# A change to a kernel

A Trainium2 kernel in raw Bass. Each change is traced through the code before it is run; then its result is given, and at the end why.

## The inputs

The reference program's inputs, by name, type and shape:

~~~text
x: float32 [128, 64, 128]
adj: int32 [128, 64, 64]
L0_gnn_W: float32 [128, 128]
L0_gnn_a: float32 [256, 1]
L0_ffn_Wg: float32 [8, 128]
L0_ffn_bg: float32 [8]
L0_ffn_W1: float32 [8, 512, 128]
L0_ffn_b1: float32 [8, 512]
L0_ffn_W2: float32 [8, 128, 512]
L0_ffn_b2: float32 [8, 128]
L1_gnn_weight: float32 [3, 128, 128]
L1_gnn_w_ih: float32 [384, 128]
L1_gnn_w_hh: float32 [384, 128]
L1_gnn_b_ih: float32 [384]
L1_gnn_b_hh: float32 [384]
L1_ffn_gate_w: float32 [128, 16]
L1_ffn_gate_b: float32 [16]
L1_ffn_w1: float32 [16, 128, 256]
L1_ffn_w2: float32 [16, 128, 256]
L1_ffn_w3: float32 [16, 256, 128]
~~~

## The kernel

This version passes the check below. Parts that the changes do not touch are left out, as marked.

~~~python
import concourse.bass as bass
from concourse import mybir
from contextlib import ExitStack
F32 = mybir.dt.float32
BF16 = mybir.dt.bfloat16
I32 = mybir.dt.int32
U32 = mybir.dt.uint32
ALU = mybir.AluOpType
ACT = mybir.ActivationFunctionType
AX = mybir.AxisListType
P = 128
GRAPHS, N, D = 128, 64, 128
TOKENS = GRAPHS * N
NT = TOKENS // P
G = 4
NG = NT // G
GN = G * P
PAIR = 2
UNROLL = 8
TURN = 4
# ... lines 21 to 24 left out
HELD = 4
FLIGHTS = 2 * UNROLL
DOUBLE = 2 * P
# ... lines 28 to 34 stand in the diff
E0, H0 = 8, 512
E1, H1 = 16, 256
TOPK = 2
LAYERS = 3
REGION = TOKENS + P
ROW = D + 1
class Steps:
    def __init__(self, sem, names):
        self.sem, self.names = sem, names.split()
    def upto(self, name, s):
        return s * len(self.names) + (self.names.index(name) + 1)
def wait(eng, steps, name, s):
    if type(s) is int and s < 0:
        return
    eng.wait_ge(steps.sem, steps.upto(name, s))
def alone(eng, c):
    eng.nop(nofuse=True)
# ... lines 52 to 69 left out
def program(nc, x, adj, gat_w, gat_wT, gat_a2, gate0_w, gate0_b, w1, b1, w2, b2,
            gnn_wT, w_ihT, w_hhT, b_ih, b_hh, gate1_w, gate1_b, w12, w3, out):
    with ExitStack() as ctx:
# ... lines 73 to 76 left out
        c.queue0 = nc.dram_tensor("queue0", (E0 * (REGION + P), ROW), F32, kind="Internal").ap()
# ... lines 78 to 80 left out
        c.x = sb("x_res", [P, NT, D])
        c.ident = sb("ident", [P, P])
        c.before = sb("before", [P, P], BF16)
# ... lines 84 to 86 left out
        c.carry = sb("carry", [P, E1])
# ... lines 88 to 108 left out
        c.landed = [[ctx.enter_context(nc.semaphore(f"landed{b}_{q}")) for q in range(SPREAD)] for b in range(TURN)]
# ... lines 110 to 116 left out
        c.rows = [sb(f"rows{q}", [P, TOPK, G, ROW]) for q in range(TURN)]
        c.slots = [sb(f"slots{q}", [P, TOPK, G], U32) for q in range(TURN)]
# ... lines 119 to 190 left out
    m.stats = sb(name + "_stats", [P, G, 6])
# ... lines 192 to 195 left out
    m.shift = sb(name + "_shift", [P, G])
# ... lines 197 to 204 left out
        last = v.bn_stats(m.stats[:, t, :], c.x[:, at.s * G + t, :])
    last.then_inc(V.sem, 1)
def statistics_2(v, c, m, V, at):
    wait(v, V, "stats", at.s)
    alone(v, c)
    for t in range(G):
        last = v.bn_aggr(m.mv[:, t, :], m.stats[:, t, :])
    last.then_inc(V.sem, 1)
def statistics_3(v, c, m, V, Gs, at):
    wait(v, V, "agg", at.s)
    wait(v, Gs, "shift", at.back(1))
    v.tensor_scalar(m.minus_mean[:], m.mv[:, :, 0], -1.0, None, ALU.mult)
    v.tensor_scalar(m.vare[:], m.mv[:, :, 1], EPS, None, ALU.add).then_inc(V.sem, 1)
def rstd_and_shift(pool, c, m, V, Gs, A, at):
    wait(pool, V, "vare", at.s)
    wait(pool, A, "normed", at.back(1))
    pool.tensor_tensor(m.rstd[:], m.vare[:], c.half_neg[:], ALU.pow).then_inc(Gs.sem, 1)
    wait(pool, Gs, "rstd", at.s)
    pool.tensor_tensor(m.shift[:], m.minus_mean[:], m.rstd[:], ALU.mult).then_inc(Gs.sem, 1)
def normalise(act, c, m, Gs, A, dst, at):
    wait(act, Gs, "shift", at.s)
    for t in range(G):
        last = act.activation(dst[:, t, 0:D], c.x[:, at.s * G + t, :], ACT.Identity,
                              bias=m.shift[:, t:t + 1], scale=m.rstd[:, t:t + 1])
# ... lines 229 to 238 left out
def route_best(v, c, r, V, at, experts_n):
    s, b = at.s, at.b
    wait(v, V, "scores", s)
    alone(v, c)
    for t in range(G):
        last = v.max(r.top[b][:, t, :], r.score[:, t, 0:experts_n])
# ... lines 245 to 248 left out
        last = v.max_index(r.where[:, t, :], r.top[b][:, t, :], r.score[:, t, 0:experts_n])
# ... lines 250 to 264 left out
def route_ranks(v, c, r, V, Q, at, experts_n):
    s, b = at.s, at.b
    carry = c.carry[:, 0:experts_n]
    wait(v, Q, "ranked", s)
    wait(v, V, "carried", at.back(1))
    v.tensor_tensor(r.rank[:], r.ps_rank[:, 0:G * experts_n].rearrange("p (t e) -> p t e", t=G),
                    carry[:, None, :].to_broadcast([P, G, experts_n]), ALU.add).then_inc(V.sem, 1)
    wait(v, V, "ranked", s)
    v.tensor_tensor(carry, r.ps_rank[:, G * experts_n:(G + 1) * experts_n], carry, ALU.add).then_inc(V.sem, 1)
    for k in range(TOPK):
        v.tensor_tensor(r.pick[k][:], r.hot[k][b][:], r.rank[:], ALU.mult).then_inc(r.picked, 1)
def route_slots(v, c, r, V, A, at):
# ... lines 277 to 281 left out
    v.tensor_copy(c.slots[s % TURN][:], r.slotf[:]).then_inc(V.sem, 1)
# ... lines 283 to 294 left out
def route_tensor(pe, c, r, V, VR, Q, at, experts_n):
    wait(pe, V, "both", at.s)
    wait(pe, VR, "carried", at.back(1))
# ... lines 298 to 305 left out
    r.score = sb(prefix + "score", [P, G, experts_n])
# ... lines 307 to 320 left out
    for one, before in zip(c.landed[q], c.landed_before[q]):
# ... lines 322 to 325 left out
def queue_rows(pool, c, queue, q, first=0, last=TOPK * G):
    for m in range(first, last):
        k, t = divmod(m, G)
        pool.indirect_dma_start(
            out=queue, out_offset=bass.IndirectOffsetOnAxis(ap=c.slots[q][:, k, t:t + 1], axis=0),
            in_=c.rows[q][:, k, t, :], in_offset=None).then_inc(c.landed[q][m % SPREAD], 16)
# ... lines 332 to 334 left out
    def sem(name):
        return ctx.enter_context(nc.semaphore(prefix + name))
# ... lines 337 to 407 left out
def table_of_rest_1(v, c, b, experts_n):
    v.tensor_copy(c.carry_i[0:1, 0:experts_n], c.carry[0:1, 0:experts_n]).then_inc(b.carry_made, 1)
# ... lines 410 to 444 left out
def load_pairs(nc, sp, c, queue, layer, experts_n, s):
    rows = nc.values_load_multi_w_load_instructions(
# ... lines 447 to 450 left out
def load_pair(sp, c, queue, layer, s, rows):
    for t in range(PAIR):
        sp.dma_start(c.xq[s % HELD][:, t, :], queue[bass.ds(rows[t], P), :]).then_inc(c.arrived[s % HELD], 16)
def begin_experts(nc, sp, c, b, queue, layer, experts_n, last):
    write_table(sp, c, b, 0, KNOWN // PACK)
    sp.wait_ge(b.written, 16 * 2)
    for q in range(TURN):
        wait_landed(sp, c, q, (last - q) // TURN + 1)
    for s in range(0, HELD, 2):
        first, second = load_pairs(nc, sp, c, queue, layer, experts_n, s)
# ... lines 461 to 472 left out
class TokenTables:
# ... lines 474 to 476 left out
        def sem(name):
            return c.semaphore("tt_" + name)
        n = self.n = experts_n
        self.batches = DOUBLES // FOUR
# ... lines 481 to 494 left out
        self.rows = sb("rows", [1, DOUBLES], I32)
# ... lines 496 to 517 left out
    def doubles_1(self, v, c):
        self.sum_counts(v, c, 0, DOUBLE.bit_length() - 1)
        v.tensor_tensor_scan(self.upto[:, 1:], self.unit[:], self.count[:], 0.0, ALU.mult, ALU.add)
        v.drain()
    def doubles_2(self, v, c):
        n = self.n
        v.tensor_tensor(self.open[:], self.upto[:], self.taken[:], ALU.subtract)
        v.tensor_tensor(self.base[:, 0:n], self.taken[:, 1:], self.upto[:, 0:n], ALU.subtract)
        v.drain()
        v.scalar_tensor_tensor(out=self.base[:, 0:n], in0=self.base[:, 0:n], scalar=float(DOUBLE),
                               in1=c.region[0:1, 0:n], op0=ALU.mult, op1=ALU.add)
        passed = self.passed[:, 0:FOUR, :]
        v.tensor_tensor(passed, self.open[:, None, 1:].to_broadcast([1, FOUR, n]),
                        bc(c.iota_single[0:1, 0:FOUR], n), ALU.is_le)
        v.scalar_tensor_tensor(out=self.taken[:], in0=self.taken[:], scalar=float(FOUR), in1=self.upto[:],
                               op0=ALU.add, op1=ALU.min)
        v.drain()
    def doubles_3(self, v, c, batch):
        n = self.n
        passed, weighed, row = self.passed[:, 0:FOUR, :], self.weighed[:, 0:FOUR, 0:n - 1], self.row[:, 0:FOUR]
        at = slice(batch * FOUR, (batch + 1) * FOUR)
        v.tensor_tensor(self.delta[:, 0:n - 1], self.base[:, 1:n], self.base[:, 0:n - 1], ALU.subtract)
        v.tensor_reduce(self.expert[:, 0:FOUR], passed, AX.X, ALU.add)
        v.drain()
        v.tensor_tensor(weighed, passed[:, :, 0:n - 1], self.delta[:, None, 0:n - 1].to_broadcast([1, FOUR, n - 1]),
                        ALU.mult)
        v.tensor_tensor(self.expert[:, 0:FOUR], self.expert[:, 0:FOUR], c.digit[0:1, :], ALU.mult)
        v.drain()
        v.tensor_reduce(row, weighed, AX.X, ALU.add)
        with self.exact():
            v.tensor_reduce(self.words[:, batch:batch + 1], self.expert[:, 0:FOUR], AX.X, ALU.add)
        v.drain()
        v.scalar_tensor_tensor(out=self.rows[:, at], in0=row, scalar=self.base[:, 0:1], in1=c.step_double[0:1, :],
                               op0=ALU.add, op1=ALU.add).then_inc(self.made, 1)
    def singles_1(self, v, c):
        n = self.n
        v.tensor_copy(c.carry_i[0:1, 0:n], c.carry[0:1, 0:n]).then_inc(self.carry_made, 1)
# ... lines 555 to 597 left out
class TileExperts:
    def __init__(self, nc, eng, tables):
        self.nc, self.eng, self.tables, self.words = nc, eng, tables, {}
    def __call__(self, slot, t):
        tables, tile = self.tables, slot.p if slot.double else (slot.p - DOUBLES) * PAIR + t
        key = (slot.double, tile // FOUR)
        if key not in self.words:
            if slot.double:
                self.eng.wait_ge(tables.made, tile // FOUR + 1)
            else:
                self.eng.wait_ge(tables.singles_made, 1)
# ... lines 609 to 613 left out
def gat_and_experts(nc, c, x, adj, gat_w, gat_wT, gat_a2, gate_w, gate_b, weights, small_weights, up_b, down_b):
    with ExitStack() as ctx:
# ... lines 616 to 619 left out
        def sem(name):
            return c.semaphore("a_" + name)
        def norm(name):
            m = Shared()
            m.stats, m.mv = sb(name + "_stats", [P, G, 6]), sb(name + "_mv", [P, G, 2])
            m.log, m.rstd, m.shift = (sb(name + n, [P, G]) for n in ("_log", "_rstd", "_shift"))
            return m
# ... lines 627 to 633 stand in the diff
        wT_sb = sb("wT", [D, D])
        a2_sb = sb("a2", [D, 2])
        wa_wide = [sb(f"wa{k}_wide", [D, N]) for k in range(2)]
        ident_b = sb("ident_b", [P, P], BF16)
        gw_sb = sb("gw", [D, E0])
        gb_sb = sb("gb", [P, E0])
        adj_sb = sb("adj", [P, NT, N], I32)
        neg = [sb(f"neg{b}", [P, G, N], BF16) for b in range(2)]
        norm1, norm2 = norm("norm1"), norm("norm2")
        xn = sb("xn", [P, G, D])
        xnT = sb("xnT", [P, GN])
# ... lines 645 to 647 left out
        pbd = sb("pbd", [P, G, P])
        rinv = sb("rinv", [P, G])
        pT = sb("pT", [P, GN])
# ... lines 651 to 654 left out
        rT = sb("rT", [P, GN])
        score = sb("score", [P, G, E0])
# ... lines 657 to 659 left out
        both = sb("both", [P, G + 1, E0], BF16)
        rank = sb("rank", [P, G, E0])
        pick = sb("pick", [P, TOPK, G, E0])
        slots, rows, xq = c.slots, c.rows, c.xq
# ... lines 664 to 668 left out
        ps_x, ps_y = (pb(name, [P, 512])[:, 0:DOUBLE] for name in ("ps_x", "ps_y"))
        ps_up = [pb(f"ps_up{b}", [P, 512]) for b in range(2)]
        ps_t = pb("ps_t", [P, GN])
# ... lines 672 to 679 stand in the diff
        loaded, next_loaded = sem("weights_loaded"), sem("next_weights_loaded")
        small_loaded, product_made = sem("small_weights_loaded"), sem("product_made")
        arrived = [sem(f"arrived{b}") for b in range(TURN)]
# ... lines 683 to 688 left out
        before = [[0] * UNROLL, c.sent_before[:]]
        sent_of = [16 * (pairs // UNROLL + (k < pairs % UNROLL)) for k in range(UNROLL)]
        VN1, VN2 = (Steps(sem(f"v_norm{k}"), "stats agg shift") for k in (1, 2))
        VM = Steps(sem("v_mask"), "neg")
        VA = Steps(sem("v_attend"), "lrelu max centred")
        VU = Steps(sem("v_update"), "rinv z xz x1")
        VS = Steps(sem("v_scores"), "scores ids top where hot both")
        VK = Steps(sem("v_ranks"), "ranked carried pick slots")
# ... lines 697 to 703 stand in the diff
            for kind, s in (("x", T), ("p", T), ("r", T - 1)):
                if 0 <= s < NG:
                    turn_of[kind, s] = len(turn_of)
        def group(s):
            return s if 0 <= s < NG else None
        def slot_of(p):
            return Slot(p) if 0 <= p < pairs else None
        def stages(T, j):
            p = FOUR * T + j - FIRST_SLOT
# ... lines 713 to 715 left out
        def _(sp):
            def load(s):
                sp.dma_start(c.x[:, s * G:(s + 1) * G, :],
                             x[s * GN:(s + 1) * GN, :].rearrange("(t p) d -> p t d", p=P)).then_inc(arrived[s % TURN], 16)
                sp.dma_start(adj_sb[:, s * G:(s + 1) * G, :],
                             adj[s * GN:(s + 1) * GN, :].rearrange("(t p) d -> p t d", p=P)).then_inc(arrived[s % TURN], 16)
# ... lines 722 to 726 left out
            for s in range(2, NG):
                load(s)
                sp.wait_ge(arrived[(s - 2) % TURN], 32 * ((s - 2) // TURN + 1))
# ... lines 730 to 738 left out
            for p in range(pairs):
                slot = Slot(p)
                if slot.double and p % FOUR == 0:
                    batch = p // FOUR
                    sp.wait_ge(tables.made, batch + 1)
                    for s in range(0 if batch == 0 else batch + 2, batch + 3):
                        wait_landed(sp, c, s % TURN, s // TURN + 1)
                    starts = values(tables.rows, p, FOUR, E0 * REGION - DOUBLE)
                if p == DOUBLES:
                    sp.wait_ge(tables.padded, 16 * (E0 + 1))
                    sp.wait_ge(tables.singles_made, 1)
# ... lines 750 to 763 left out
                if p == DOUBLES - 1:
                    sp.wait_ge(tables.carry_made, 1)
                    for one in range(E0):
                        pad_one(nc, sp, c, tables, c.queue0, one)
            sp.wait_ge(tables.real_made, 1)
            more = [sp.value_load(tables.real[0:1, tile:tile + 1], min_val=1, max_val=2) for tile in range(FLIGHTS)]
            for tile in range(FLIGHTS):
                k, t = divmod(tile, PAIR)
                sp.wait_ge(sent[t][k], more[tile] * 16 + (before[t][k] + 16 * (DOUBLES // UNROLL)))
                alone(sp, c)
            for at in (At(0, 0), At(0, 1)):
                load_group(sp, c, adj, at)
            for t in range(PAIR):
                for k in range(UNROLL):
                    sp.wait_ge(sent[t][k], before[t][k] + sent_of[k])
# ... lines 779 to 790 stand in the diff
                for t in range(PAIR):
                    pool.indirect_dma_start(
                        out=c.result0, out_offset=bass.IndirectOffsetOnAxis(ap=ids[slot.k][:, t, :].bitcast(U32), axis=0),
# ... lines 794 to 805 stand in the diff
            v.memset(eps[:], EPS)
            for b in range(2):
                v.memset(h[b][:, :, D:D + 1], 1.0)
# ... lines 809 to 811 left out
            tables.begin(v)
            v.memset(pbd[:], 0.0).then_inc(fixed, 1)
            v.wait_ge(c.constants_made, 1)
            v.tensor_copy(ident_b[:], c.ident[:])
            v.tensor_copy(c.carry[:], c.region[:, 0:E1]).then_inc(fixed, 1)
# ... lines 817 to 821 left out
            def stats(m, V, s):
                for t in range(G):
                    last = v.bn_stats(m.stats[:, t, :], c.x[:, s * G + t, :])
                last.then_inc(V.sem, 1)
            def aggregate(m, V, s):
                wait(v, V, "stats", s)
                alone(v, c)
                for t in range(G):
                    last = v.bn_aggr(m.mv[:, t, :], m.stats[:, t, :])
                last.then_inc(V.sem, 1)
            def shift(m, V, A, s):
                wait(v, A, "rstd", s)
                v.scalar_tensor_tensor(out=m.shift[:], in0=m.mv[:, :, 0], scalar=-1.0, in1=m.rstd[:],
                                       op0=ALU.mult, op1=ALU.mult).then_inc(V.sem, 1)
            def stats_1(s):
                v.wait_ge(arrived[s % TURN], 32 * (s // TURN + 1))
                alone(v, c)
                stats(norm1, VN1, s)
            def mask(s):
                wait(v, QX, "s", s - 2)
                v.tensor_scalar(neg[s % 2][:], adj_sb[:, s * G:(s + 1) * G, :], 0.0, NEG, ALU.is_le,
                                ALU.mult).then_inc(VM.sem, 1)
            def attend(s):
                wait(v, AE, "e", s)
                v.scalar_tensor_tensor(out=e[:], in0=e[:], scalar=0.2, in1=e[:], op0=ALU.mult,
                                       op1=ALU.max).then_inc(VA.sem, 1)
                wait(v, VA, "lrelu", s)
                v.tensor_reduce(rowmax[:], e[:], AX.X, ALU.max).then_inc(VA.sem, 1)
                wait(v, VA, "max", s)
                v.tensor_tensor(e[:], e[:], bc(rowmax[:], N), ALU.subtract).then_inc(VA.sem, 1)
            def mixed(s):
                wait(v, QA, "mixed", s)
                v.reciprocal(halves(rinv[:].unsqueeze(2)), half_o[:, :, :, D:D + 1]).then_inc(VU.sem, 1)
                wait(v, VU, "rinv", s)
                wait(v, AZ, "elu", s - 1)
                v.tensor_tensor(halves(z[:]), half_o[:, :, :, 0:D], halves(bc(rinv[:], D)), ALU.mult).then_inc(VU.sem, 1)
            def update(s):
                xs = c.x[:, s * G:(s + 1) * G, :]
                wait(v, VU, "z", s)
                v.scalar_tensor_tensor(out=xz[:], in0=z[:], scalar=-1.0, in1=xs, op0=ALU.max, op1=ALU.add).then_inc(VU.sem, 1)
                wait(v, VU, "xz", s)
                wait(v, AZ, "elu", s)
# ... lines 864 to 870 stand in the diff
                wait(v, VS, "scores", s)
                alone(v, c)
                for t in range(G):
                    last = v.max(top[:, t, :], score[:, t, :])
                last.then_inc(VS.sem, 1)
                wait(v, VS, "top", s)
                alone(v, c)
                for t in range(G):
                    last = v.max_index(where[:, t, :], top[:, t, :], score[:, t, :])
                last.then_inc(VS.sem, 1)
                v.tensor_tensor(c.gap[:, s * G:(s + 1) * G], top[:, :, 1], top[:, :, 0], ALU.subtract)
                wait(v, VS, "where", s)
                v.tensor_tensor(hot[:], c.iota_e[:, None, None, 0:E0].to_broadcast([P, TOPK, G, E0]),
                                bc(where[:, :, 0:TOPK].rearrange("p t k -> p k t"), E0), ALU.is_equal).then_inc(VS.sem, 1)
# ... lines 885 to 891 stand in the diff
                                carry[:, None, :].to_broadcast([P, G, E0]), ALU.add).then_inc(VK.sem, 1)
                wait(v, VK, "ranked", s)
                v.tensor_tensor(carry, ranks_ps[:, G * E0:(G + 1) * E0], carry, ALU.add).then_inc(VK.sem, 1)
                v.tensor_tensor(pick[:], hot[:], rank[:, None, :, :].to_broadcast([P, TOPK, G, E0]),
                                ALU.mult).then_inc(VK.sem, 1)
                wait(v, VK, "pick", s)
                with nc.allow_low_precision(reason="one term of each sum is not zero, a whole number"):
                    v.tensor_reduce(slots[s % TURN][:], pick[:], AX.X, ALU.add).then_inc(VK.sem, 1)
# ... lines 900 to 943 left out
            stats_1(0)
            aggregate(norm1, VN1, 0)
            copy_products()
            mask(0)
            shift(norm1, VN1, AN1, 0)
# ... lines 949 to 954 stand in the diff
                if now:
                    begin(now)
                rest(at_up, at_down)
                if before_g is not None:
                    update(before_g)
                if T == NG + 2:
                    tables.singles_1(v, c)
                now, at_up, at_down = stages(T, 1)
                if g is not None:
                    attend(g)
                if now:
                    begin(now)
                if two_back is not None:
                    place(two_back)
                rest(at_up, at_down)
# ... lines 970 to 975 stand in the diff
                if before_g is not None:
                    shift(norm2, VN2, AN2, before_g)
                if now:
                    begin(now)
                if next_g is not None:
                    stats_1(next_g)
                    aggregate(norm1, VN1, next_g)
                rest(at_up, at_down)
                if next_g is not None:
                    mask(next_g)
# ... lines 986 to 993 stand in the diff
                if g is not None:
                    mixed(g)
# ... lines 996 to 1005 stand in the diff
                    v.tensor_scalar(c.den[:], c.gap[:], 1.0, None, ALU.add)
                    v.drain()
# ... lines 1008 to 1011 left out
        def _(act):
            expert_of = TileExperts(nc, act, tables)
# ... lines 1014 to 1017 left out
            def inverse_std(m, V, A, s):
                wait(act, V, "agg", s)
                act.activation(m.log[:], m.mv[:, :, 1], ACT.Ln, bias=eps[:]).then_inc(A.sem, 1)
                wait(act, A, "log", s)
                act.activation(m.rstd[:], m.log[:], ACT.Exp, scale=-0.5).then_inc(A.sem, 1)
# ... lines 1023 to 1027 left out
            def normalise_1(s):
                wait(act, VN1, "shift", s)
                if s:
                    act.wait_ge(turned, turn_of["x", s - 1] + 1)
                alone(act, c)
                normalise_to(xn, norm1, s).then_inc(AN1.sem, 1)
            def normalise_2(s):
                wait(act, VN2, "shift", s)
                if s >= TURN:
                    wait_landed(act, c, s % TURN, s // TURN)
                alone(act, c)
                normalise_to(rows[s % TURN][:, 0, :, :], norm2, s).then_inc(AN2.sem, 1)
            def copy_turned(kind, s, dst):
                act.wait_ge(turned, turn_of[kind, s] + 1)
                act.activation(dst[:], ps_t[:], ACT.Copy).then_inc(turned_out, 1)
            def copy_rows(s):
                wait(act, AN2, "normed", s)
                act.activation(rows[s % TURN][:, 1, :, 0:D], rows[s % TURN][:, 0, :, 0:D], ACT.Copy).then_inc(AC.sem, 1)
            def copy_e(s):
                wait(act, QX, "s", s)
                act.activation(e[:], ps_s[:, 0:G * N].rearrange("p (t n) -> p t n", t=G), ACT.Copy).then_inc(AE.sem, 1)
            def copy_h(s):
                wait(act, QX, "h", s)
                wait(act, QA, "mixed", s - 2)
                act.activation(h[s % 2][:, :, 0:D], ps_h.rearrange("p (t d) -> p t d", t=G), ACT.Copy,
                               bias=-1.0).then_inc(AH.sem, 1)
            def exps(s):
                wait(act, VA, "centred", s)
                if s:
                    act.wait_ge(turned, turn_of["p", s - 1] + 1)
                alone(act, c)
                for q in range(2):
                    cells = slice(q * N, (q + 1) * N)
                    last = act.activation(pbd[cells, :, q * N:(q + 1) * N], e[cells, :, :], ACT.Exp)
                last.then_inc(AA.sem, 1)
            def elus(s):
                wait(act, VU, "z", s)
                wait(act, VU, "x1", s - 1)
                act.activation(elu[:], z[:], ACT.Exp, bias=1.0).then_inc(AZ.sem, 1)
# ... lines 1067 to 1078 left out
                                          ACT.Relu, bias=up_b[:, bass.ds(expert_of(slot, 0) * chunks + q, 1)])
                last.then_inc(hT_act, 1)
            inverse_std(norm1, VN1, AN1, 0)
# ... lines 1082 to 1087 stand in the diff
                if now:
                    turn_out(now)
                if at_up:
                    relu(at_up)
                now, at_up, _ = stages(T, 1)
                if g is not None:
                    copy_e(g)
                if now:
                    turn_out(now)
                if g is not None:
                    copy_h(g)
# ... lines 1099 to 1128 left out
                if T == NG + 1:
# ... lines 1130 to 1132 left out
                    wait(act, VS, "both", NG - 1)
                    act.activation(c.gap[:], c.gap[:], ACT.Exp).then_inc(c.prob_step, 1)
        @block.tensor
        def _(pe):
            expert_of = TileExperts(nc, pe, tables)
# ... lines 1138 to 1141 left out
            def turn_in(kind, s, tile):
                pe.wait_ge(turned_out, turn_of[kind, s])
                for t in range(G):
                    last = pe.transpose(ps_t[:, t * P:(t + 1) * P], tile[:, t, :], c.ident[:])
# ... lines 1146 to 1164 stand in the diff
                    pe.matmul(ps_s[q * N:(q + 1) * N, 0:G * N], wa_wide[1][:],
                              xnT[:].rearrange("p (t q n) -> p t q n", t=G, q=2)[:, :, q, :], start=True, stop=False)
                for q in range(2):
                    for t in range(G):
                        pe.matmul(ps_s[q * N:(q + 1) * N, t * N:(t + 1) * N],
# ... lines 1170 to 1178 stand in the diff
                                     c.ones[:], both[:, u:u + 1, :].to_broadcast([P, G - u, E0]),
                                     start=False, stop=(u == G - 1))
                last.then_inc(QK.sem, 1)
# ... lines 1182 to 1188 stand in the diff
                last.then_inc(QA.sem, 1)
            def expert_slot(now, at_up, at_down):
                if now:
# ... lines 1192 to 1217 left out
                if at_down:
# ... lines 1219 to 1221 left out
                    for t in range(PAIR):
                        for q in range(chunks):
                            first = q * DOUBLE + t * P if at_down.double else t * wide + q * P
                            last = pe.matmul(ps_y[:, t * D:(t + 1) * D], hT[at_down.b][:, first:first + P],
                                             down[:, bass.ds(expert_of(at_down, t) * wide + q * P, P)],
                                             start=(q == 0), stop=(q == chunks - 1))
# ... lines 1228 to 1233 stand in the diff
                if two_back is not None:
                    score_rows(two_back)
                expert_slot(*stages(T, 0))
                if g is not None:
                    project(g)
                if two_back is not None:
                    rank_rows(two_back)
                expert_slot(*stages(T, 1))
                if g is not None:
                    wait(pe, AA, "exp", g)
                    turn_in("p", g, pbd)
                expert_slot(*stages(T, 2))
                if g is not None:
                    mix(g)
                if before_g is not None:
                    wait(pe, AN2, "normed", before_g)
                    turn_in("r", before_g, rows[before_g % TURN][:, 0, :, 0:D])
                if T == NG + 1:
                    pe.wait_ge(small_loaded, 16 * len(small_weights))
                    pe.wait_ge(turned_out, len(turn_of))
                    wait(pe, VK, "carried", NG - 1)
# ... lines 1255 to 1265 left out
def gru_and_routing(nc, c, adj, weights, table):
    pairs, layers = NG // 2, LAYERS
    with ExitStack() as ctx:
# ... lines 1269 to 1272 left out
        def sem(name):
            return c.semaphore("g_" + name)
# ... lines 1275 to 1279 left out
        xn = [sb(f"xn{b}", [P, G, D]) for b in two]
# ... lines 1281 to 1287 left out
        rT = sb("rT", [P, GN])
# ... lines 1289 to 1301 left out
        VR = Steps(sem("v_run"), "reset cand diff scaled state")
        VH = Steps(sem("v_head"), "add0 x2")
        VN = Steps(sem("v_head_norm"), "stats agg vare")
        VE = Steps(sem("v_edges"), "edges")
        QH, AH, GH = Steps(sem("q_head"), "turned"), Steps(sem("a_head"), "state"), Steps(sem("g_head"), "rstd shift")
        AN = Steps(sem("a_head_norm"), "normed")
        VT = Steps(sem("v_tail"), "x3 stats agg vare ids")
        VS = Steps(sem("v_scores"), "scores top where wheref hot0 hot1 both")
        VK = Steps(sem("v_ranks"), "ranked carried slot0 slot1 slots gap")
        QT1, QT2, QT3, QT4 = (Steps(sem(f"q_tail{k}"), n) for k, n in enumerate(("back", "turned", "scored", "ranked")))
        AT0, AT1 = Steps(sem("a_tail_norm"), "normed"), Steps(sem("a_tail_rows"), "rT rows_copied")
        AT2 = Steps(sem("a_tail_probs"), "p0 p1")
        GT = Steps(sem("g_tail"), "rstd shift")
# ... lines 1315 to 1323 left out
        def after(eng, s, u, back=0):
# ... lines 1325 to 1331 left out
        def group(n, b):
            return At(n, b)
        @block.sync
        def _(sp):
# ... lines 1336 to 1349 left out
            sp.wait_ge(next_loaded, 16 * NG * len(weights))
            begin_experts(nc, sp, c, table, c.queue1, 1, E1, NG - 5)
        @block.gpsimd
        def _(pool):
            def rows_of(group, m, tick=None, u=None, back=0):
                if group < 0:
                    return
                if m == 0:
                    wait(pool, VK, "slots", group)
                    wait(pool, AT1, "rows_copied", group)
# ... lines 1360 to 1394 left out
        def _(pe):
            def run(n, l, b, inside=None):
# ... lines 1397 to 1400 left out
                if l == 0:
                    wait(pe, AN, "normed", at.s)
# ... lines 1403 to 1410 left out
                tokens = tok[b] if l else xn[b]
                for t in range(G):
                    last = pe.matmul(ps_n[b][:, t * P:(t + 1) * P], tokens[:, t, :], edges[b][:, t, :],
                                     start=True, stop=True)
                last.then_inc(s_agged, 1)
# ... lines 1416 to 1426 stand in the diff
                pe.matmul(ps_n[b][:], c.w_agg[:, l, 2 * D:3 * D], agg[b][:], start=True,
                          stop=True).then_inc(s_gates, 1)
            def head(at):
                wait(pe, AN, "normed", at.s)
                wait(pe, AH, "state", at.s - 1)
                for t in range(G):
                    last = pe.transpose(ps_m[:, t * P:(t + 1) * P], xn[at.b][:, t, :], c.ident[:])
# ... lines 1434 to 1440 left out
            def tail_turn(at):
                wait(pe, AT0, "normed", at.s)
# ... lines 1443 to 1445 left out
            def tail_score(at):
                wait(pe, AT1, "rT", at.s)
# ... lines 1448 to 1451 left out
            def body(n, has_head, has_run, has_tail):
                pa = [group(n - 1, b) for b in two] if has_tail else None
# ... lines 1454 to 1456 left out
                if has_tail:
                    if has_run:
                        wait(pe, AH, "state", At(n, 1).s)
                    wait(pe, AT1, "rT", pa[0].s - 1)
# ... lines 1461 to 1463 left out
                if has_tail:
                    wait(pe, VT, "x3", pa[0].s)
                    tail_back(n, 1)
                def first_turn():
                    wait(pe, VK, "carried", pa[0].s - 1)
# ... lines 1469 to 1473 left out
                if has_tail:
                    tail_score(pa[0])
                    wait(pe, VT, "x3", pa[1].s)
# ... lines 1477 to 1479 left out
                if has_tail:
                    tail_rank(pa[0])
                    if not has_run:
                        wait(pe, VK, "carried", pa[0].s)
# ... lines 1484 to 1486 left out
                if has_head:
                    if has_tail:
                        wait(pe, AT1, "rT", pa[1].s)
# ... lines 1490 to 1500 left out
        def _(act):
# ... lines 1502 to 1521 left out
            def tail_rows(at):
                wait(act, QT2, "turned", at.s)
                wait(act, QT3, "scored", at.back(1))
                act.activation(rT[:], ps_rows[at.b][:], ACT.Copy).then_inc(AT1.sem, 1)
                rows = c.rows[at.s % TURN]
                act.activation(rows[:, 1, :, 0:D], rows[:, 0, :, 0:D], ACT.Copy).then_inc(AT1.sem, 1)
            def tail_probs(at):
                wait(act, VK, "gap", at.s)
# ... lines 1530 to 1534 left out
            def norm_tail(at):
                if at.s >= TURN:
                    wait_landed(act, c, at.s % TURN, at.s // TURN)
                normalise(act, c, tail_norm, GT, AT0, c.rows[at.s % TURN][:, 0, :, :], at)
            def norm_head(at):
# ... lines 1540 to 1542 left out
                normalise(act, c, head_norm, GH, AN, xn[at.b], at)
            def body(n, has_head, has_run, has_tail):
                pa = [group(n - 1, b) for b in two] if has_tail else None
                nx = [group(n + 1, b) for b in two] if has_head else None
                order = [(l, b) for l in range(layers) for b in two]
                for k, (l, b) in enumerate(order):
                    if has_run and l:
                        tok_out(n, l, b)
                    before = (n, *order[k - 1]) if k else (n - 1, *order[-1])
                    if has_run if k else has_tail:
# ... lines 1553 to 1558 stand in the diff
                        head(group(n, 1))
                    if has_run if k else has_tail:
                        new_out(*before)
                    if k == 1 and has_tail and (type(n) is not int or n >= 2):
# ... lines 1563 to 1570 stand in the diff
                        tail_probs(pa[0])
                    if has_run:
                        gate_r(n, l, b)
                    if k == 5 and has_tail and has_head:
                        tail_probs(pa[0])
                if not has_run and not has_head:
                    tail_probs(pa[1])
# ... lines 1578 to 1581 left out
        def _(v):
# ... lines 1583 to 1591 left out
            def gates_2(n, l, b):
# ... lines 1593 to 1598 left out
                if l == layers - 1:
                    if type(n) is not int or n >= 1:
                        wait(v, QT1, "back", group(n - 1, b).s)
# ... lines 1602 to 1612 left out
            def make_edges(at):
                v.wait_ge(arrived[at.b], 32 * at.half + 32)
                for q in two:
                    rows = slice(q * N, (q + 1) * N)
# ... lines 1617 to 1626 left out
            def tail_ids(at):
                if at.s >= TURN:
                    wait_landed(v, c, at.s % TURN, at.s // TURN)
                v.tensor_copy(c.rows[at.s % TURN][:, :, :, D:ROW].bitcast(I32),
                              c.ids[:, :, at.s * G:(at.s + 1) * G].unsqueeze(3)).then_inc(VT.sem, 1)
            def body(n, has_head, has_run, has_tail):
                pa = [group(n - 1, b) for b in two] if has_tail else None
                nx = [group(n + 1, b) for b in two] if has_head else None
                for k, (l, b) in enumerate([(l, b) for l in range(layers) for b in two]):
# ... lines 1636 to 1661 left out
                    if k == 2 and n == pairs - 1:
                        wait(v, VK, "carried", NG - 5)
# ... lines 1664 to 1668 left out
class Pair:
# ... lines 1670 to 1674 left out
    def first(self, n):
        return type(self.i) is int and self.s < n
def experts(nc, c, layer, queue, result, experts_n, chunks, up, down, up_b, down_b, table, late, next_adj, finish):
    pairs = tiles_of(experts_n) // PAIR
# ... lines 1679 to 1681 left out
    with ExitStack() as ctx:
# ... lines 1683 to 1686 left out
        def sem(name):
            return c.semaphore(f"e{layer}_" + name)
# ... lines 1689 to 1696 left out
        ps_h = [pb(f"ps_h{b}", [P, PAIR, wide]) for b in range(2)]
        ps_y = [pb(f"ps_y{b}", [P, 512]) for b in range(2)]
# ... lines 1699 to 1702 left out
        before = [[c.landed_before[k // SPREAD][k % SPREAD] for k in range(UNROLL)], c.sent_before[:]]
# ... lines 1704 to 1736 left out
        def _(sp):
            more = []
            for s in range(HELD, pairs, 2):
# ... lines 1740 to 1745 left out
                rows = load_pairs(nc, sp, c, queue, layer, experts_n, s)
# ... lines 1747 to 1830 left out
        def _(act):
# ... lines 1832 to 1848 left out
            def silu_body(now, at_up, at_down, expert_of):
                if now:
                    turned_out(now)
                if at_up:
                    act.wait_ge(h_made, at_up.done())
                    act.activation(gate[at_up.k % 4][:], ps_h[at_up.k % 2][:, :, 0:H1], ACT.Silu).then_inc(gate_made, 1)
# ... lines 1855 to 1930 left out
class Finish:
    def __init__(self, nc, ctx, c, out, y):
        def sem(name):
            return ctx.enter_context(nc.semaphore("o_" + name))
# ... lines 1935 to 1938 left out
    def move(self, sp):
# ... lines 1940 to 1953 left out
        sp.wait_ge(self.stored, 16 * NG)
# ... lines 1955 to 2014 left out
~~~

## The check

Each version is built for the chip and then run in the instruction-level simulator with its race detector on. The run must end, and the outputs must be finite and agree with the reference within bounds. A version can fail by a data race, a semaphore race, a deadlock, NaN or inf, wrong values, a read of memory that it has not written, or a refusal by the build. The simulator fills memory that was never written with NaN and refuses most reads of bytes that still belong to an earlier tile.

## Change 1, to the kernel above

~~~diff
--- before.py
+++ after.py
@@ -28,7 +28,8 @@
 FOUR = 4
 DOUBLES = 56
 SINGLES = 24
-FIRST_SLOT = 22
+FIRST_SLOT = 21
+EARLY = 5
 OUT_BUFFERS = 8
 NEG = -float(1 << 55)
 EPS = 1e-5
@@ -627,7 +628,7 @@
         (up, _), (down, _) = weights
         chunks, wide = H0 // P, H0
         pairs = DOUBLES + SINGLES // PAIR
-        turns = (pairs + 2 + FIRST_SLOT) // FOUR
+        turns = -(-(pairs + 2 + FIRST_SLOT) // FOUR)
         tables = TokenTables(nc, ctx, c, E0)
         tables.exact = lambda: nc.allow_low_precision(reason="whole numbers, below two to the twentieth")
         w_sb = sb("w", [D, D])
@@ -672,8 +673,10 @@
         ps_s = pb("ps_s", [P, 512])
         ps_o = pb("ps_o", [P, 2, GN])
         ps_h = ps_o[:, 0, :]
-        scores_ps = ps_o[:, 0, 0:G * E0]
-        ranks_ps = ps_o[:, 1, 0:(G + 1) * E0]
+        def scores_at(s):
+            return ps_y[:, 0:G * E0] if s + 2 < EARLY else ps_o[:, 0, 0:G * E0]
+        def ranks_at(s):
+            return ps_y[:, G * E0:G * E0 + (G + 1) * E0] if s + 2 < EARLY else ps_o[:, 1, 0:(G + 1) * E0]
         half_o = ps_o[:, :, 0:2 * (D + 1)].rearrange("p b (j d) -> p b j d", j=2)
         def halves(ap):
             return ap.rearrange("p (b j) d -> p b j d", b=2)
@@ -697,7 +700,7 @@
         AN1, AN2 = (Steps(sem(f"a_norm{k}"), "log rstd normed") for k in (1, 2))
         AH, AE = Steps(sem("a_h"), "h"), Steps(sem("a_scores"), "e")
         AA, AZ, AC = Steps(sem("a_attend"), "exp"), Steps(sem("a_elu"), "elu"), Steps(sem("a_rows"), "rows")
-        QX, QA = Steps(sem("q_project"), "h s"), Steps(sem("q_attend"), "mixed")
+        QX, QA = Steps(sem("q_project"), "s h"), Steps(sem("q_attend"), "mixed")
         QR, QK = Steps(sem("q_route"), "scored"), Steps(sem("q_ranks"), "ranked")
         turn_of = {}
         for T in range(NG + 1):
@@ -779,12 +782,11 @@
         @block.gpsimd
         def _(pool):
             make_constants(pool, c)
-            def send_rows(s, first):
-                if first == 0:
-                    wait(pool, VK, "slots", s)
-                    wait(pool, AC, "rows", s)
-                    alone(pool, c)
-                queue_rows(pool, c, c.queue0, s % TURN, first, first + 2)
+            def send_rows(s):
+                wait(pool, VK, "slots", s)
+                wait(pool, AC, "rows", s)
+                alone(pool, c)
+                queue_rows(pool, c, c.queue0, s % TURN)
             def send_results(slot):
                 pool.wait_ge(y_copied, slot.p + 1)
                 alone(pool, c)
@@ -794,12 +796,11 @@
                         in_=y[slot.k][:, t, :], in_offset=None).then_inc(sent[t][slot.k], 16)
             for T in range(turns):
                 for j in range(FOUR):
-                    s = group(T - 2 if j else T - 3)
-                    if s is not None:
-                        send_rows(s, 2 * (j - 1) if j else 6)
                     at_down = stages(T, j)[2]
                     if at_down:
                         send_results(at_down)
+                    if j == 1 and group(T - 2) is not None:
+                        send_rows(T - 2)
         @block.vector
         def _(v):
             expert_of = TileExperts(nc, v, tables)
@@ -864,7 +865,7 @@
                 v.scalar_tensor_tensor(out=xs, in0=elu[:], scalar=1.0, in1=xz[:], op0=ALU.min, op1=ALU.add).then_inc(VU.sem, 1)
             def route(s):
                 wait(v, QR, "scored", s)
-                v.tensor_tensor(score[:], scores_ps.rearrange("p (t e) -> p t e", t=G),
+                v.tensor_tensor(score[:], scores_at(s).rearrange("p (t e) -> p t e", t=G),
                                 gb_sb[:, None, :].to_broadcast([P, G, E0]), ALU.add).then_inc(VS.sem, 1)
                 v.tensor_copy(rows[s % TURN][:, :, :, D:ROW].bitcast(I32),
                               c.ids[:, :, s * G:(s + 1) * G].unsqueeze(3)).then_inc(VS.sem, 1)
@@ -885,7 +886,7 @@
                 wait(v, VS, "hot", s)
                 v.tensor_tensor(both[:, 0:G, :], hot[:, 0, :, :], hot[:, 1, :, :], ALU.add).then_inc(VS.sem, 1)
             def place(s):
-                carry = c.carry[:, 0:E0]
+                carry, ranks_ps = c.carry[:, 0:E0], ranks_at(s)
                 wait(v, QK, "ranked", s)
                 wait(v, VK, "carried", s - 1)
                 v.tensor_tensor(rank[:], ranks_ps[:, 0:G * E0].rearrange("p (t e) -> p t e", t=G),
@@ -949,6 +950,31 @@
             for T in range(turns):
                 g, before_g, two_back, next_g = group(T), group(T - 1), group(T - 2), group(T + 1)
                 batch = T - 4
+                if T < EARLY:
+                    stats_1(next_g)
+                    aggregate(norm1, VN1, next_g)
+                    if before_g is not None:
+                        update(before_g)
+                    shift(norm1, VN1, AN1, next_g)
+                    if before_g is not None:
+                        wait(v, VU, "x1", before_g)
+                        stats(norm2, VN2, before_g)
+                        aggregate(norm2, VN2, before_g)
+                    mask(next_g)
+                    attend(g)
+                    if before_g is not None:
+                        shift(norm2, VN2, AN2, before_g)
+                    if two_back is not None:
+                        route(two_back)
+                    mixed(g)
+                    if two_back is not None:
+                        place(two_back)
+                    if batch == 0:
+                        wait(v, VK, "carried", batch + 2)
+                        tables.doubles_1(v, c)
+                        tables.doubles_2(v, c)
+                        tables.doubles_3(v, c, batch)
+                    continue
                 now, at_up, at_down = stages(T, 0)
                 if two_back is not None:
                     route(two_back)
@@ -970,6 +996,9 @@
                 if before_g is not None:
                     stats(norm2, VN2, before_g)
                     aggregate(norm2, VN2, before_g)
+                if 0 <= batch < tables.batches:
+                    wait(v, VK, "carried", batch + 2)
+                    tables.doubles_1(v, c)
                 if T == NG + 2:
                     tables.singles_2(v, c)
                 now, at_up, at_down = stages(T, 2)
@@ -986,8 +1015,7 @@
                 if T == NG + 2:
                     tables.singles_3(v, c)
                 if 0 <= batch < tables.batches:
-                    wait(v, VK, "carried", batch + 2)
-                    tables.doubles_1(v, c)
+                    tables.doubles_2(v, c)
                 now, at_up, at_down = stages(T, 3)
                 if next_g is not None:
                     shift(norm1, VN1, AN1, next_g)
@@ -996,10 +1024,8 @@
                 if now:
                     begin(now)
                 if 0 <= batch < tables.batches:
-                    tables.doubles_2(v, c)
+                    tables.doubles_3(v, c, batch)
                 rest(at_up, at_down)
-                if 0 <= batch < tables.batches:
-                    tables.doubles_3(v, c, batch)
                 if T == NG + 2:
                     tables.real_tiles(v, c)
                     v.wait_ge(c.prob_step, 1)
@@ -1082,6 +1108,22 @@
             normalise_1(0)
             for T in range(turns):
                 g, before_g, next_g = group(T), group(T - 1), group(T + 1)
+                if T < EARLY:
+                    copy_turned("x", g, xnT)
+                    inverse_std(norm1, VN1, AN1, next_g)
+                    normalise_1(next_g)
+                    if before_g is not None:
+                        inverse_std(norm2, VN2, AN2, before_g)
+                    copy_e(g)
+                    exps(g)
+                    copy_h(g)
+                    copy_turned("p", g, pT)
+                    if before_g is not None:
+                        normalise_2(before_g)
+                        copy_turned("r", before_g, rT)
+                        copy_rows(before_g)
+                    elus(g)
+                    continue
                 now, at_up, _ = stages(T, 0)
                 if g is not None:
                     copy_turned("x", g, xnT)
@@ -1146,19 +1188,17 @@
                 last.then_inc(turned, 1)
             def score_rows(s):
                 pe.wait_ge(turned_out, turn_of["r", s] + 1)
-                wait(pe, VU, "z", min(s + 1, NG - 1))
+                if s + 2 < EARLY:
+                    wait(pe, VK, "carried", s - 1)
+                else:
+                    wait(pe, VU, "z", min(s + 1, NG - 1))
+                scores_ps = scores_at(s)
                 for t in range(G):
                     last = pe.matmul(scores_ps[:, t * E0:(t + 1) * E0], rT[:, t * P:(t + 1) * P], gw_sb[:],
                                      start=True, stop=True)
                 last.then_inc(QR.sem, 1)
             def project(s):
                 pe.wait_ge(turned_out, turn_of["x", s] + 1)
-                wait(pe, VU, "z", s - 1)
-                wait(pe, VS, "scores", s - 2)
-                for t in range(G):
-                    last = pe.matmul(ps_h[:, t * D:(t + 1) * D], xnT[:, t * P:(t + 1) * P], w_sb[:],
-                                     start=True, stop=True)
-                last.then_inc(QX.sem, 1)
                 wait(pe, VM, "neg", s)
                 wait(pe, AE, "e", s - 1)
                 for q in range(2):
@@ -1170,9 +1210,17 @@
                                   xnT[:, t * P + q * N:t * P + (q + 1) * N], wa_wide[0][:], start=False, stop=False)
                 pe.matmul(ps_s[:, 0:G * N], ident_b[:], neg[s % 2][:].rearrange("p t n -> p (t n)"),
                           start=False, stop=True).then_inc(QX.sem, 1)
+                wait(pe, VU, "z", s - 1)
+                if s >= EARLY:
+                    wait(pe, VS, "scores", s - 2)
+                for t in range(G):
+                    last = pe.matmul(ps_h[:, t * D:(t + 1) * D], xnT[:, t * P:(t + 1) * P], w_sb[:],
+                                     start=True, stop=True)
+                last.then_inc(QX.sem, 1)
             def rank_rows(s):
                 wait(pe, VS, "both", s)
                 wait(pe, VK, "carried", s - 1)
+                ranks_ps = ranks_at(s)
                 pe.matmul(ranks_ps, c.before[:], both[:].rearrange("p t e -> p (t e)"), start=True, stop=False)
                 for u in range(G):
                     last = pe.matmul(ranks_ps[:, (u + 1) * E0:(G + 1) * E0].rearrange("p (t e) -> p t e", e=E0),
@@ -1182,7 +1230,8 @@
             def mix(s):
                 pe.wait_ge(turned_out, turn_of["p", s] + 1)
                 wait(pe, AH, "h", s)
-                wait(pe, VK, "carried", s - 2)
+                if s >= EARLY:
+                    wait(pe, VK, "carried", s - 2)
                 for t in range(G):
                     last = pe.matmul(half_o[:, t // 2, t % 2, :], pT[:, t * P:(t + 1) * P], h[s % 2][:, t, :],
                                      start=True, stop=True)
@@ -1228,6 +1277,21 @@
                     last.then_inc(y_made, 1)
             for T in range(turns):
                 g, before_g, two_back = group(T), group(T - 1), group(T - 2)
+                if T < EARLY:
+                    wait(pe, AN1, "normed", g)
+                    turn_in("x", g, xn)
+                    project(g)
+                    wait(pe, AA, "exp", g)
+                    turn_in("p", g, pbd)
+                    if two_back is not None:
+                        score_rows(two_back)
+                    mix(g)
+                    if before_g is not None:
+                        wait(pe, AN2, "normed", before_g)
+                        turn_in("r", before_g, rows[before_g % TURN][:, 0, :, 0:D])
+                    if two_back is not None:
+                        rank_rows(two_back)
+                    continue
                 if g is not None:
                     wait(pe, AN1, "normed", g)
                     turn_in("x", g, xn)
@@ -1416,11 +1480,13 @@
                 if l == 0:
                     wait(pe, AH, "state", at.s)
                     pe.matmul(ps_hn[b][:], c.w_hh[:, 2 * D:3 * D], h[:], start=True, stop=True)
-                if inside:
+                if inside and l == 0:
                     inside()
                 after(pe, s_z, u, 1)
                 pe.matmul(ps_r[:], c.w_hh[:, 0:D], h[:], start=True, stop=False)
                 pe.matmul(ps_z[:], c.w_hh[:, D:2 * D], h[:], start=True, stop=False)
+                if inside and l:
+                    inside()
                 after(pe, s_aggT, u)
                 pe.matmul(ps_r[:], c.w_agg[:, l, 0:D], agg[b][:], start=False, stop=True)
                 pe.matmul(ps_z[:], c.w_agg[:, l, D:2 * D], agg[b][:], start=False, stop=True)
@@ -1553,6 +1619,8 @@
                         gate_z(*before)
                     if k == 5 and has_head and has_run:
                         head(nx[0])
+                    if k == 2 and has_tail:
+                        norm_tail(pa[0])
                     if has_run:
                         agg_out(n, l, b)
                     if k == 0 and has_run:
@@ -1563,8 +1631,8 @@
                         tail_probs(group(n - 2, 1))
                     if k in (2, 3) and has_tail:
                         tail_rows(pa[k - 2])
-                    if k in (1, 2) and has_tail:
-                        norm_tail(pa[k - 1])
+                    if k == 2 and has_tail:
+                        norm_tail(pa[1])
                     if k in (4, 5) and has_head:
                         norm_head(nx[k - 4])
                     if k == 5 and has_tail and not has_head:
~~~

### Trace

1. Hunks in order.
   - `FIRST_SLOT` 21, new `EARLY = 5`, and `turns` rounded up.
   - `scores_at`/`ranks_at`: for groups 0..2, columns 0..31 and 32..71 of the `ps_y` bank, otherwise `ps_o`.
   - `QX` is renamed "s h".
   - Pool: one `send_rows(T-2)` at j=1, after `send_results`.
   - Vector: `route` and `place` use the new views. There is a new order for T<5, and `doubles_1/2/3` start earlier in the turn.
   - Act: new order for T<5.
   - PE: changed waits in `score_rows`, `project` and `mix`. `project` does s before h. New order for T<5.
   - GRU: `inside` runs after the opening `ps_r`/`ps_z` matmuls when l>0. `norm_tail(pa[0])` moves from k=1 to k=2.

2. Counts. NG=16 and pairs=56+12=68. `turns` = ceil(91/4)=23; the old value was 92/4=23. `p = 4T+j-21`. At T=4, j=3 it is -2, and the first slot is T=5, j=1. Skipping `expert_slot` and `begin` for T<5 drops no slot. If up and down trail by one slot each (the `stages` body is left out), the last down, p=67, falls at 4T+j=90, so T=22, j=2. That fits.

3. Transpose order. `turn_of` counts x T, p T, r T-1. Early PE runs `turn_in` x, p, r, and early Act runs `copy_turned` x, p, r. For T=1 the indices are 2, 3, 4 on both sides. `ps_t` is rewritten only after `pe.wait_ge(turned_out, turn_of[kind, s])`. Closed.

4. Does the early order deadlock? Turn T=2 is walked.
   - Vector: `stats_1(3)`, `aggregate`, then `update(1)`, which needs "elu" 1 from Act's T=1. `shift(norm1,3)` then needs "rstd" 3.
   - Act: `copy_turned("x",2)`, `inverse_std(3)` after "agg" 3, `normalise_1(3)` after "shift" 3, then `inverse_std(norm2,1)` after Vector's "agg" 1.
   - PE: `project(2)` needs "neg" 2 (Vector T=1), "e" 1 and "z" 1.
   - Act `copy_e(2)`, Vector `attend(2)`, Act `exps(2)`, and PE `turn_in("p",2)` follow one another.
   - PE `score_rows(0)` needs only the r 0 copy. `mix(2)` needs "h" 2 and the p copy, and Act does those without Vector.
   - Vector: `shift(norm2,1)`, `route(0)`, `mixed(2)`. PE `turn_in("r",1)` needs "normed" 1, then `rank_rows(0)` needs "both" 0. Vector's `place(0)` and Act's `elus(2)` end the turn.
   No engine waits on something behind its own wait. T=0 and T=4 have the same shape with terms missing or shifted.

5. Shared counters. VU must run rinv, z, xz, x1. `mixed(s)` precedes `update(s)`, which is ahead of `mixed(s+1)`. AN1 and AN2 keep log, rstd, normed for each group. VN1 keeps stats, agg, shift, with group 5's set finished at T=4. T=5 then starts on `next_g` 6, so nothing is done twice. QX: `project` increments after the s group, then after h, matching "s h". `mask(s)` asks for "s" of s-2 by name. Closed.

6. Scores and ranks now share one bank. Can PE write scores(1) while Vector reads ranks(0)? `wait(pe, VK, "carried", s - 1)` comes after both rank reads in `place(0)`. Can PE write ranks(1) during the read of scores(1)? `wait(pe, VS, "both", s)` covers it. The Trainium skill's PSUM page says a `first_mm` clears the written-bits of the bank but not the data. For T<5 the rank chain is the only accumulating group there, and no scores matmul enters it. Its opening matmul covers all 40 columns. Closed.

7. Does the first expert use of `ps_y` collide with `place(2)`? The first down slot is p=0 at T=5, j=3. PE has already run `rank_rows(3)`, whose "carried" 2 wait covers the last `ps_y` read. Closed there, whatever the left-out down waits are.

8. `ps_o` without the removed waits. `project(4)` omits "scores" 2 and `mix(4)` omits "carried" 2, but the scores and ranks of groups 0..2 never touch `ps_o`. Bank 0 is guarded by "z" 3 before h is written, and by "h" 4 before `mix(4)`. At T=5 `score_rows(3)` waits for "z" 4, `project(5)` for "scores" 3, and `mix(5)` for "carried" 3. The s half that now precedes the z wait writes only `ps_s`, guarded by "e" s-1. The crossover holds.

9. Single buffers. `xnT` is rewritten after `turned` for x(T+1), which PE issues after both halves of `project(T)`; the Trainium skill's TensorE page gives in-order matmul completion. `rT` for r(T-1) is written after a transpose behind `score_rows(T-2)`. `pbd` waits for the previous p turn. Norm `mv` is rewritten after `shift`, which waited for "rstd". `stats(norm2)` reads `c.x` after an explicit "x1" wait. Its earlier place relied on later Vector waits, so the new wait is needed and present.

10. Initial writes. `pbd`, `eps` and the ones column of `h` are set by Vector before its loop, and Act and PE reach them through later Vector increments ("agg", "centred", "neg"). Act lines 1099 to 1128 are left out. Anything special there for T<5 is now skipped, but no printed line shows such a thing.

11. Tables. Batch 0 runs at T=4 after `place(2)`, with its drains intact. From T=5 `doubles_1` waits for "carried" T-2, produced by `place` at j=1 of the same turn, before it. Batch b is made at T=b+4 and first used at T=b+5, j=1. Batch 13 is at T=17, and the singles are made at T=18 for slot 56 at T=19, j=1.
    SP batch 0 needs landed groups 0, 1, 2; Pool sends group 2 at T=4, j=1. Results sent ahead of it at turn T belong to batches up to T-6, needing groups up to T-4. No cycle.

12. GRU on PE. Could `inside` damage the open `ps_r`/`ps_z` groups? Previously it ran before the `s_z` wait that frees those banks, and `ps_r` was written straight after it, so its outputs could hardly live there. Other banks see the same PE order. The bindings themselves are left out.

13. GRU on Act. Is `norm_tail(pa[0])` too late for its reader? It now follows `gate_z` of tick 1 at k=2. A `first_turn` inside run k=1 would deadlock: PE would wait for "normed" before closing the `ps_z` that `gate_z` needs. Inside run k=2 (l=1), PE waits after opening r/z with `s_z` of tick 1 already met, and Act's `norm_tail` needs nothing from that run. `tail_rows(pa[0])` at k=2 still follows it. The binding is in left-out lines 1469 to 1473. The new l>0 branch fits k=2, though the printed lines do not prove it. Pool's `rstd` for pa[1] waits for "normed" of pa[0], and its reader `norm_tail(pa[1])` is still later in k=2.

14. Weighing. No printed race, cycle or miscount was found. The riskiest new access is `ps_y` shared by scores, ranks and the first down product, closed by `wait(pe, VK, "carried", s - 1)` in `score_rows` and `rank_rows` and by `wait(pe, VS, "both", s)` in `rank_rows`. The remaining doubt is the tick of `first_turn`, where an error would be a deadlock. The forecast is a pass.

Verdict before the run: it passes the check (chance of passing: 84 in 100).

### Result

The version passed the check. It also gave the right result on a Trainium2 chip.

## Why change 1 passed

A near version failed with a data race:

~~~text
RaceCondition: Single-core race (core 0)
READ(x_res) without proper synchronization with prior op WRITE(x_res) which is DVE instruction #50, but this READ is only synchronized with DVE instructions through #49.
Prior Instruction I-2366 : DVE TensorScalarPtr wait:S[a_a_elu]>=1 out=[dt.float32@x_res_set:[[8192, 128], [1, 512]]] in=[dt.float32@a_elu_set:[[512, 128], [1, 512]], 1, dt.float32@a_xz_set:[[512, 128], [1, 512]]] op0=AluOpType.min reverse0=False op1=AluOpType.add reverse1=False apply_transpose=False is_tensor_scalar_addr=False is_scalar_tensor_tensor=True is_tensor_tensor_scan=False negate_second_output=False  update:S[a_v_update]++1
[cut]
~~~

From that version to this one:

~~~diff
--- before.py
+++ after.py
@@ -958,4 +958,5 @@
                     shift(norm1, VN1, AN1, next_g)
                     if before_g is not None:
+                        wait(v, VU, "x1", before_g)
                         stats(norm2, VN2, before_g)
                         aggregate(norm2, VN2, before_g)
~~~

The easiest break is the early Vector order. In the passing kernel, `update(before_g)` was followed by `attend(g)` or `place(two_back)` before `stats(norm2, VN2, before_g)`. Their waits on Vector increments issued after "x1" (for example `wait(v, VA, "lrelu", s)`) showed that the x1 write had finished.

For T < `EARLY`, only `shift(norm1, VN1, AN1, next_g)` stands between them. It waits on Act's "rstd", which depends on "agg" of `next_g`, issued before `update`. So it proves nothing about the x1 write. `wait(v, VU, "x1", before_g)` supplies the missing order.

Without that line the near version raced. The prior op is the `TensorScalarPtr` with `op0=min`, `op1=add`, in `a_elu_set` and `a_xz_set`, out `x_res`, `update:S[a_v_update]++1`. That is the last operation of `update`. The reader is cut from the message. It is likely a `bn_stats` of norm2, since the only differing line stands before `stats(norm2, ...)`. "Only synchronized ... through #49" fits `wait(v, VU, "xz", s)` as the last Vector wait.

The deciding rule is in the message and the Trainium skill's VectorE page: program order or the DRAIN does not make a same-engine read-after-write safe.

The trace in hindsight. The forecast was right. Step 9 decided the case that the near run exposes: it names the explicit "x1" wait and says that the earlier place leaned on later Vector waits. Step 14 ranked the `ps_y` sharing as riskier, and steps 6 and 7 close that with the "carried" and "both" waits.



Step 2 assumed the trailing of up and down slots. Steps 10, 12 and 13 rested on left-out lines: Act's special turns, the bank behind `inside`, and the tick of `first_turn`. The pass settles for the simulator that these break nothing, and the right result on the chip agrees. It does not show which tick binds `first_turn`.

To carry over. When a same-engine writer and reader are moved closer together in raw Bass, check which later instruction's wait used to prove the write complete. If none is left between them, require a wait that proves the write complete, for example on the writer's own increment, or an explicit drain.
